# A change to a kernel

A Trainium2 kernel in raw Bass. Each change is traced through the code before it is run; then its result is given, and at the end why.

## The inputs

From the reference program:

~~~python
kernel_name = 'mk_perceiver_d2_seqx_r8_b15bf7'
~~~

The reference program's inputs, by name, type and shape:

~~~text
x: float32 [1, 64, 128]
ctx_1024: float32 [1, 6272, 128]
L0_xattn_Wq: float32 [128, 128]
L0_xattn_bq: float32 [128]
L0_xattn_Wk: float32 [128, 128]
L0_xattn_bk: float32 [128]
L0_xattn_Wv: float32 [128, 128]
L0_xattn_bv: float32 [128]
L0_xattn_Wo: float32 [128, 128]
L0_xattn_bo: float32 [128]
L0_attn_Wq: float32 [16, 64, 128]
L0_attn_bq: float32 [16, 64]
L0_attn_Wk: float32 [16, 64, 128]
L0_attn_bk: float32 [16, 64]
L0_attn_Wv: float32 [16, 64, 128]
L0_attn_bv: float32 [16, 64]
L0_attn_proj: float32 [1024, 128]
L0_ffn_router_w: float32 [128, 8]
L0_ffn_w1: float32 [8, 128, 128]
L0_ffn_w2: float32 [8, 128, 128]
L0_ffn_shared_gate_up: float32 [128, 256]
L0_ffn_shared_down: float32 [128, 128]
L0_ffn_shared_gate_w: float32 [128, 1]
L1_xattn_Wq: float32 [128, 128]
L1_xattn_bq: float32 [128]
L1_xattn_Wk: float32 [128, 128]
L1_xattn_bk: float32 [128]
L1_xattn_Wv: float32 [128, 128]
L1_xattn_bv: float32 [128]
L1_xattn_Wp: float32 [128, 128]
L1_xattn_bp: float32 [128]
L1_xattn_q_gamma: float32 [8]
L1_xattn_q_beta: float32 [8]
L1_xattn_k_gamma: float32 [8]
L1_xattn_k_beta: float32 [8]
L1_attn_qkv_w: float32 [384, 128]
L1_attn_qkv_b: float32 [384]
L1_attn_proj_w: float32 [128, 128]
L1_attn_proj_b: float32 [128]
L1_ffn_gate_w: float32 [128, 32]
L1_ffn_shared_gate_w: float32 [128, 256]
L1_ffn_shared_up_w: float32 [128, 256]
L1_ffn_shared_down_w: float32 [256, 128]
L1_ffn_routed_gate_w: float32 [32, 128, 256]
L1_ffn_routed_up_w: float32 [32, 128, 256]
L1_ffn_routed_down_w: float32 [32, 256, 128]
~~~

## The kernel

This version passes the check below. Parts that the changes do not touch are left out, as marked.

~~~python
from contextlib import ExitStack
import numpy as np
import concourse.bass as bass
from concourse import mybir
F32 = mybir.dt.float32
F32R = mybir.dt.float32r
U32 = mybir.dt.uint32
ALU = mybir.AluOpType
ACT = mybir.ActivationFunctionType
AX = mybir.AxisListType.X
P = 128
T = 64
D = 128
S = 6272
H = 16
DH = D // H
NG = 4
HG = H // NG
GC = HG * DH
GQ = HG * T
NT = S // P
BT = 4
NB = -(-NT // BT)
CW = BT * P
AUG = DH + 1
SH = 16
SD = 64
NP_ = SH // 2
E0, E1 = 8, 32
F0, F1 = 128, 256
EW = 3 * F1
EPS = 1e-5
XSCALE = DH ** -0.5
QROWS = 3 * GC
COPIES = P // GC
KC = [(0, 2), (2, 4), (4, 7), (7, 10), (10, NB)]
CTX_PIECES = [0, 512, 1536, 3072, 4608, S]
KEYS_AHEAD = 6
KEY_COPIES = (0, 1, 0)
SHIFT_ROWS = (3, 7)
STEPS_OF_GROUP = [[0]] + [[b, b + 1] for b in range(1, NB, 2)]
PROBS = 3
SCORE_BANKS = 3
ACC = 3
def halves(i):
    return [(t, min(t + 2, tiles(i))) for t in range(0, tiles(i), 2)]
def half_no(G, i, h=0):
    return G * HALVES + 2 * i + h
def slot_list():
    out = [("max", 1, 0), ("shift", 0, 0)]
    for g in range(1, NG):
        out += [("max", g, k) for k in range(1, NB)]
        if g + 1 < NG:
            out += [("max", g + 1, 0)]
        out += [("shift", g, 0)]
    return out
SLOTS = slot_list()
EARLY_SLOTS = 2
def slots_of_steps():
    out, at, blocks = [], EARLY_SLOTS, 0
    for g in range(NG):
        for step in STEPS_OF_GROUP:
            blocks += len(step)
            ahead = EARLY_SLOTS + 1 + -(-(NB + 1) * blocks // NB)
            upto = min(len(SLOTS) - (blocks < (NG - 1) * NB), ahead)
            out.append(list(range(at, upto)))
            at = upto
    assert at == len(SLOTS)
    return out
STEP_SLOTS = slots_of_steps()
READS_OF_LAYER = NB + len(SLOTS)
def uses_before(l):
    return l * READS_OF_LAYER + NB
STEPS = 2 * (NB + 1)
DONE = {"out": 4, "ln1": 6, "qk": 10, "v": 14, "probs": 16, "z": 16, "ln2": 18, "ffn": 24, "h": STEPS, "ln3": STEPS}
ACT_DONE = {"ln1": 4, "v": 10, "exp": 10, "ln2": 16, "ffn": 18, "ln3": STEPS}
HI_DONE = {"scores": 3, "z": 5, "h": 9, "y": 11}
def v_schedule(c):
    return range(c // 2 + 2, c // 2 + 3) if c in (-4, -2) else range(max(2, c + 2), min(NB, c + 3))
def v_bank(l, c):
    return 2 + c % 2 if l == 0 else c % 4
def width(c):
    return min(CW, S - c * CW)
def tiles(i):
    return min(BT, NT - i * BT)
HALVES = sum(len(halves(i)) for i in range(NB))
HE_CHUNKS = [(0, 2), (2, 8), (8, 16), (16, 24), (24, E1)]
FIRST = [("wk0", P, D), ("bk0", P, 1)]
EARLY = [("wv0", P, D), ("wq0x3", P, NG * QROWS), ("bq0x3", QROWS, NG), ("wo0", P, D)]
LATE = [("wqa", P, SH * SD), ("wka", P, SH * SD), ("wva", P, SH * SD), ("proja", P, NP_ * D),
        ("bqa", P, NP_), ("bka", P, NP_), ("bva", P, SH),
        ("w1", P, (E0 + 2) * F0), ("w2", P, E0 * D), ("sdown0", P, D), ("router0", P, E0 + 1)]
CONST = [("ident", P, P), ("avg", P, P), ("sel", P, 2 * AUG), ("fold", P, T), ("hmask", QROWS, HG),
         ("headmask", P, H), ("causal", P, T), ("iota", P, E1), ("cos", T, DH), ("sin", T, DH),
         ("qgb", QROWS, 2), ("kgb", P, 2), ("x", T, D)]
ROWS = [("bv0", T, D), ("bo0", T, D), ("bv1", T, D), ("bp1", T, D), ("bproj1", T, D), ("bqkv1", T, 3 * D)]
# ... lines 97 to 99 left out
PACKS = {"first": FIRST, "early": EARLY, "late": LATE, "const": CONST, "rows": ROWS, "small1": SMALL1, "raw1": RAW1, "tail1": TAIL1}
def words(pack):
    return sum(w for _, _, w in PACKS[pack])
NEAR = (3 * S - words("tail1")) // EW
assert (E1 - NEAR) * EW <= words("first") + words("early") + words("late")
def perceiver(nc, ctxT, packs, experts, out):
    with ExitStack() as ctx:
        def sb(name, shape, dt=F32):
            return ctx.enter_context(nc.sbuf_tensor(name, shape, dt))
        def sem(name):
            return ctx.enter_context(nc.semaphore(name))
        ps = ctx.enter_context(nc.psum_tensor("ps", [P, 8, 512], F32))
        arena = sb("arena", [P, 3 * S])
        ctx_sb, khi, klo = arena[:, 0:S], arena[:, S:2 * S], arena[:, 2 * S:3 * S]
        kst = sb("kst", [P, 2, S], F32R)
        qst = sb("qst", [P, NG, GQ], F32R)
        vaug = sb("vaug", [P, NT, H, AUG])
        prob = sb("prob", [P, PROBS, BT * GQ])
# ... lines 118 to 124 left out
        spread = sb("spread", [P, P])
# ... lines 126 to 134 left out
        mx = sb("mx", [P, 2, NB])
        mneg = sb("mneg", [P, 2])
        mhl = sb("mhl", [P, 2, GC])
# ... lines 138 to 143 left out
        view = {}
# ... lines 145 to 153 left out
        ident = view["ident"]
        yT = yT2[:, 0:T]
# ... lines 156 to 158 left out
        q_a, q_b, q_d, q_n = (scratch[:, k * GQ:(k + 1) * GQ] for k in range(4))
# ... lines 160 to 163 left out
        SL = (E0 + 2) // 2
# ... lines 165 to 170 left out
        def expert(e):
            return arena[:, e * EW:(e + 1) * EW] if e < NEAR else w0[:, (e - NEAR) * EW:(e - NEAR + 1) * EW]
# ... lines 173 to 189 left out
        max_read = sem("max_read")
        shift_cols = sem("shift_cols")
        shift_ready = sem("shift_ready")
        scores_done = sem("scores_done")
        exp_done = sem("exp_done")
# ... lines 195 to 206 left out
        def nth(tag):
            return int(tag[2:]) + 1
        def ev(name):
            if name not in once:
                once[name] = sem(name)
            return once[name]
        block = ctx.enter_context(nc.Block())
        @block.sync
        def _(sp):
            def load(pack):
                t, at = base[pack]
                rmax = max(r for _, r, _ in PACKS[pack])
                sp.dma_start(t[0:rmax, at:at + words(pack)], packs[pack][0:rmax, :]).then_inc(in_pack[pack], 16)
            def stack(l, g, k):
                G = NG * l + g
                b0, b1 = KC[k]
                a, b = b0 * CW, min(b1 * CW, S)
                sp.wait_ge(k_split, l * NB + min(b1, NB))
                if G >= 2:
                    sp.wait_ge(scores_done, half_no(G - 2, 0) + min(2 * b1, HALVES))
                else:
                    sp.wait_ge(ones_set, G + 1)
                for c, low in enumerate(KEY_COPIES):
                    sp.dma_start(kst[c:P:COPIES, G % 2, a:b].bitcast(F32),
                                 (klo if low else khi)[g * GC:(g + 1) * GC, a:b]).then_inc(in_stack[G % 2][k], 16)
            def load_experts(i, e0, e1):
                t, at = (arena, e0 * EW) if e0 < NEAR else (w0, (e0 - NEAR) * EW)
                sp.dma_start(t[:, at:at + (e1 - e0) * EW], experts[:, e0 * EW:e1 * EW]).then_inc(in_exp[i], 16)
            def ctx_piece(i):
                a, b = CTX_PIECES[i], CTX_PIECES[i + 1]
                sp.dma_start(ctx_sb[:, a:b], ctxT[:, a:b]).then_inc(in_ctx[i], 16)
            load("first")
            for i in range(len(in_ctx)):
# ... lines 240 to 251 left out
            for g in (2, 3):
                for k in range(len(KC)):
                    stack(0, g, k)
            sp.wait_ge(ev("l1_weights"), 1)
            load("late")
            for g in range(2):
# ... lines 258 to 260 left out
            load_experts(1, NEAR, E1)
            sp.wait_ge(v_set, 2 * NB)
            first = S // EW
            load_experts(0, 0, first)
# ... lines 265 to 267 left out
            for s in range(2):
                for k in range(len(KC)):
                    sp.wait_ge(in_stack[s][k], 48 * 4)
            load("tail1")
            load_experts(2, first, NEAR)
            sp.wait_ge(ev("out_ready"), 1)
            sp.dma_start(out, x).then_inc(out_stored, 16)
            sp.wait_ge(out_stored, 16)
        @block.gpsimd
        def _(pool):
            cols = kst[:, 0, :].bitcast(F32)
            nc.gpsimd.memset(cols[:, 0:2 * S // 3], 1.0)
            pool.wait_ge(ln_y, 1)
            nc.gpsimd.memset(cols[:, 2 * S // 3:S], 1.0).then_inc(ones_set, 1)
            pool.wait_ge(ones_set, 1)
            nc.gpsimd.memset(vaug[:, :, :, DH], 1.0).then_inc(v_ones, 1)
            pool.wait_ge(v_ones, 1)
            pool.wait_ge(q_ready, 1)
            nc.gpsimd.memset(kst[:, 1, :].bitcast(F32), 1.0).then_inc(ones_set, 1)
            pool.wait_ge(ones_set, 2)
            pool.wait_ge(av_done, NG * NB)
            nc.gpsimd.memset(flat[:, 0:1024], 0.0).then_inc(ev("qbd_zero"), 1)
            pool.wait_ge(ev("qbd_zero"), 1)
            nc.gpsimd.memset(qst[0:GC, :, :].bitcast(F32), 0.0).then_inc(ev("shift_zero"), 1)
            pool.wait_ge(ev("shift_zero"), 1)
            for c in range(NB):
                a, b = c * CW, c * CW + width(c)
                pool.wait_ge(k_rstd, c + 1)
                nc.gpsimd.tensor_tensor(klo[:, a:b], klo[:, a:b], khi[:, a:b], ALU.mult).then_inc(k_scaled, 1)
        @block.scalar
        def _(act):
            n = [0]
            def link(ins):
                n[0] += 1
                ins.then_inc(act_step, 1)
                act.wait_ge(act_step, n[0])
            act.dma_start(consts[:, :], packs["const"]).then_inc(in_pack["const"], 16)
            nc.scalar.preload_act_table_set("natural_log_exp_and_others")
            def v_out(l, c):
                k = tiles(c)
                act.wait_ge(v_proj, l * NB + c + 1)
                nc.scalar.activation(vaug[:, BT * c:BT * c + k, :, 0:DH],
                                     ps[:, v_bank(l, c), 0:k * D].rearrange("p (t h d) -> p t h d", t=k, h=H),
                                     ACT.Copy).then_inc(v_set, 1)
            def keys0(c):
                a, b = c * CW, c * CW + width(c)
                act.wait_ge(k_proj, c + 1)
                nc.scalar.activation(khi[:, a:b].bitcast(F32R), ps[:, c % 2, 0:width(c)], ACT.Identity,
                                     bias=view["bk0"]).then_inc(k_full, 1)
            key_step = [0]
            def keys_until(n):
                for step in range(key_step[0], n):
                    c = step // 2
                    if step % 2 == 0 and c < NB:
                        a, b = c * CW, c * CW + width(c)
                        act.wait_ge(k_proj, NB + c + 1)
                        nc.scalar.activation(klo[:, a:b], ps[:, c % 2, 0:width(c)], ACT.Identity, bias=bk1g[:, 0:1],
                                             scale=view["kgb"][:, 0:1])
                        nc.scalar.activation(khi[:, a:b], ps[:, c % 2, 0:width(c)], ACT.Square,
                                             bias=bk1c[:, 0:1]).then_inc(k_sq, 1)
                    if step % 2 and c >= 1:
                        v = (c - 1) % 2
                        a, b = (c - 1) * CW, (c - 1) * CW + width(c - 1)
                        act.wait_ge(k_var, c)
                        link(nc.scalar.activation(khi[:, a:b], ps[:, 2 + v, 0:b - a], ACT.Ln, bias=eps_col[:, 0:1]))
                        nc.scalar.activation(khi[:, a:b], khi[:, a:b], ACT.Exp, scale=-0.5).then_inc(k_rstd, 1)
                    key_step[0] = step + 1
            def exps(l):
                for g in range(NG):
                    for i in range(NB):
                        G = NG * l + g
                        B = G * NB + i
                        if B >= PROBS:
                            act.wait_ge(av_done, B - PROBS + 1)
                        for h, (t0, t1) in enumerate(halves(i)):
                            n = half_no(G, i, h)
                            act.wait_ge(scores_done, n + 1)
                            nc.scalar.activation(prob[:, B % PROBS, t0 * GQ:t1 * GQ],
                                                 ps[:, n % SCORE_BANKS, 0:(t1 - t0) * GQ],
                                                 ACT.Exp, scale=XSCALE).then_inc(exp_done, 1)
            def norm_std(tag):
                act.wait_ge(ln_var, nth(tag))
                link(nc.scalar.activation(lnv[:, 0:1], mv[:, 1:2], ACT.Ln, bias=eps_col[0:T, 0:1]))
                nc.scalar.activation(rstd[:, 0:1], lnv[:, 0:1], ACT.Exp, scale=-0.5).then_inc(ln_std, 1)
            act.wait_ge(ev("eps_set"), 1)
            norm_std("ln0")
            act.wait_ge(in_pack["first"], 16)
            for c in range(-KEYS_AHEAD, NB):
                if c + KEYS_AHEAD < NB:
# ... lines 357 to 359 left out
            exps(0)
            act.wait_ge(ev("l1_weights"), 1)
            for s in range(2):
                for k in range(len(KC)):
                    act.wait_ge(in_stack[s][k], 48 * 2)
            keys_until(ACT_DONE["ln1"])
            norm_std("ln1")
            keys_until(ACT_DONE["v"])
            act.wait_ge(ev("sa0_shifted"), 1)
            nc.scalar.activation(sa_s[:], sa_s[:], ACT.Exp, scale=SD ** -0.5).then_inc(ev("sa0_exp"), 1)
            keys_until(ACT_DONE["exp"])
            act.wait_ge(ev("sa0_v"), 1)
            nc.scalar.activation(sa_v[0:T, :], ps[0:T, 4:6, :].rearrange("p a b -> p (a b)"),
                                 ACT.Copy).then_inc(ev("sa0_vs"), 1)
# ... lines 374 to 408 left out
            nc.scalar.activation(f1_sig[:, 1, :], ps[0:T, 5, 0:F1], ACT.Tanh, scale=0.5).then_inc(ev("shared_tanh"), 1)
            act.wait_ge(ev("top1_score"), 1)
            act.wait_ge(ev("ffn1_gu"), 1)
            nc.scalar.activation(f1_sig[:, 0, :], ps[0:T, 4, 0:F1], ACT.Tanh, scale=stat[0:T, 11:12]).then_inc(ev("ffn1_sig"), 1)
        @block.vector
        def _(dve):
            n = [0]
            def link(ins):
                n[0] += 1
                ins.then_inc(dve_step, 1)
                dve.wait_ge(dve_step, n[0])
            V = nc.vector
            def norm(tag, copies=1):
                link(V.bn_stats(st6[:, :], x))
                V.bn_aggr(mv[:, :], st6[:, :]).then_inc(ln_var, 1)
                dve.wait_ge(ln_var, nth(tag))
                dve.wait_ge(ln_std, nth(tag))
                V.tensor_scalar(y[:, :], x, mv[:, 0:1], rstd[:, 0:1], ALU.subtract, ALU.mult).then_inc(ln_y, 1)
                dve.wait_ge(ln_ps, nth(tag))
                V.tensor_copy(yT2[:, 0:copies * T].rearrange("p (c t) -> p c t", t=T),
                              ps[:, 7, 0:T].unsqueeze(1).to_broadcast([P, copies, T])).then_inc(ln_yT, 1)
            def stack_queries(rows):
                V.tensor_copy(q_b.bitcast(F32R), rows)
                link(V.tensor_scalar(q_a, rows, qsel[:, 2:3], None, ALU.mult))
                for h in range(HG):
                    r = slice(h * GC, (h + 1) * GC)
                    last = V.scalar_tensor_tensor(qst[r, :, h * T:(h + 1) * T], q_b[r, :].rearrange("p (g q) -> p g q", g=NG),
                                                  qsel[r, COPIES:COPIES + 1], q_a[r, :].rearrange("p (g q) -> p g q", g=NG),
                                                  ALU.mult, ALU.add)
                last.then_inc(q_ready, 1)
            def max_pair(n, k):
                dve.wait_ge(max_made, n + 1)
                b0 = 4 + 2 * (n % 2)
                V.tensor_reduce(mx[:, :, k], ps[:, b0:b0 + 2, 0:width(k)], AX, ALU.max).then_inc(max_read, 1)
                if k == NB - 1:
                    shift(n + 1)
            def max_slot(l, s):
                kind, g, k = SLOTS[s]
                n = uses_before(l) + s
                if kind == "max":
                    max_pair(n, k)
                    return
                dve.wait_ge(max_made, n + 1)
                V.tensor_tensor(qst[0:GC, g, :], ps[0:GC, 4 + 2 * (n % 2), 0:GQ], qst[0:GC, g, :].bitcast(F32),
                                ALU.add).then_inc(shift_ready, 1)
                dve.wait_ge(shift_ready, NG * l + g + 1)
                dve.sem_inc(max_read, 1)
            def shift(reads):
                dve.wait_ge(max_read, reads)
                link(V.tensor_reduce(mneg[:, :], mx[:, :, :], AX, ALU.max))
                link(V.tensor_scalar(mneg[:, :], mneg[:, :], -1.0, None, ALU.mult))
                hi, lo = (mhl[:, :, r] for r in SHIFT_ROWS)
                link(V.tensor_copy(hi.bitcast(F32R), mneg[:, :]))
                V.tensor_tensor(lo.bitcast(F32R), mneg[:, :], hi, ALU.subtract).then_inc(shift_cols, 1)
            def copy_acc(G):
                dve.wait_ge(av_done, NB * (G + 1))
                if G >= 1:
                    dve.wait_ge(o_ready, G)
                V.tensor_copy(avsb[:, :], ps[:, ACC, 0:GQ]).then_inc(acc_copied, 1)
            key_step = [0]
            def keys_until(n):
                for c in range(key_step[0], min(n, NB)):
                    a, b = c * CW, c * CW + width(c)
                    dve.wait_ge(k_scaled, c + 1)
                    V.tensor_scalar(khi[:, a:b].bitcast(F32R), klo[:, a:b], view["kgb"][:, 1:2], None,
                                    ALU.add).then_inc(k_full, 1)
                    dve.wait_ge(k_full, NB + c + 1)
                    V.scalar_tensor_tensor(klo[:, a:b], klo[:, a:b], view["kgb"][:, 1:2], khi[:, a:b],
                                           ALU.add, ALU.subtract).then_inc(k_split, 1)
                    key_step[0] = c + 1
            def split(c):
                a, b = c * CW, c * CW + width(c)
                dve.wait_ge(k_full, c + 1)
                V.scalar_tensor_tensor(klo[:, a:b], ps[:, c % 2, 0:width(c)], view["bk0"], khi[:, a:b],
                                       ALU.add, ALU.subtract).then_inc(k_split, 1)
            def cross(l):
                G0 = NG * l
                for k in range(NB):
                    if l == 0 and k + KEYS_AHEAD < NB:
                        split(k + KEYS_AHEAD)
                    max_pair(l * READS_OF_LAYER + k, k)
                for s in range(EARLY_SLOTS):
                    max_slot(l, s)
                for n, slots in enumerate(STEP_SLOTS):
                    g, j = divmod(n, len(STEPS_OF_GROUP))
                    for s in slots:
                        max_slot(l, s)
                    if j == 0 and g >= 1:
                        copy_acc(G0 + g - 1)
                    if l == 0 and g == NG - 1 and j == 1:
                        dve.wait_ge(ev("l1_wkps"), 1)
                        V.tensor_copy(wk1c[:, :], ps[:, 7, 0:D])
                        V.tensor_copy(bk1c[:, :], ps[:, 7, D:D + 1])
                        V.tensor_tensor(bk1g[:, :], ps[:, 7, D:D + 1], view["kgb"][:, 0:1], ALU.mult)
                        V.tensor_copy(bq1c[:, :], ps[:, 7, D + 1:D + 2])
                        V.tensor_copy(qgb1[0:QROWS, :], view["qgb"])
                        V.tensor_copy(qgb1[QROWS:P, :], ps[QROWS:P, 7, D + 2:D + 4]).then_inc(ev("l1_wk"), 1)
                        dve.wait_ge(ev("l1_wqps"), 1)
                        V.tensor_copy(wq1c[:, :], ps[:, 5, 0:D]).then_inc(ev("l1_weights"), 1)
                copy_acc(G0 + NG - 1)
            def cross_out(l, bv, bo, tag):
                dve.wait_ge(o_ready, NG * (l + 1))
                o = ps[0:T, ACC, GQ:GQ + H * AUG].rearrange("p (h a) -> p h a", a=AUG)
                link(V.reciprocal(stat[0:T, 0:H], o[:, :, DH]))
                att = y[:, :].rearrange("p (h a) -> p h a", a=DH)
                link(V.tensor_tensor(att, o[:, :, 0:DH], stat[0:T, 0:H].unsqueeze(2).to_broadcast([T, H, DH]), ALU.mult))
                V.tensor_tensor(y[:, :], y[:, :], bv, ALU.add).then_inc(ev(f"{tag}_att"), 1)
                link(V.tensor_tensor(x, x, bo, ALU.add))
                dve.wait_ge(ev(f"{tag}_attps"), 1)
                V.tensor_copy(attT[:, :], ps[:, 6, 0:T]).then_inc(ev(f"{tag}_attT"), 1)
                dve.wait_ge(ev(f"{tag}_proj"), 1)
                link(V.tensor_tensor(x, ps[0:T, 6, 128:256], x, ALU.add))
            def shifted_scores(tag):
                s3 = sa_s[:].rearrange("p (j k) -> p j k", k=T)
                scores3 = ps[:, 6, :].rearrange("p (j k) -> p j k", k=T)
                dve.wait_ge(ev(f"{tag}_scores"), 1)
                link(V.tensor_reduce(stat[:, 0:8], scores3, AX, ALU.max))
                V.tensor_tensor(s3, scores3, stat[:, 0:8].unsqueeze(2).to_broadcast([P, 8, T]),
                                ALU.subtract).then_inc(ev(f"{tag}_shifted"), 1)
            def turned(tag, half):
                dve.wait_ge(ev(f"{tag}_pT"), half + 1)
                V.tensor_copy(sa_pT[0:T, half * 512:(half + 1) * 512], ps[0:T, 4 + half, :]).then_inc(ev(f"{tag}_pTs"), 1)
# ... lines 531 to 537 left out
            V.tensor_copy(spread.rearrange("p (j c) -> p j c", c=COPIES),
                          q_n[:, 0:GC].unsqueeze(2).to_broadcast([P, GC, COPIES])).then_inc(ev("spread"), 1)
            link(V.tensor_tensor(qsel[:, COPIES:], qsel[:, 0:1], qsel[:, 1:2], ALU.add))
            link(V.tensor_tensor(qsel[:, COPIES:], qsel[:, COPIES:], qsel[:, 2:3], ALU.subtract))
            norm("ln0")
            dve.wait_ge(in_pack["first"], 16)
            split(0)
            dve.wait_ge(in_pack["early"], 16)
            dve.wait_ge(ev("q0_ps"), 1)
            link(V.tensor_copy(q_n[:, T:T + 1], ps[:, 6, T:T + 1]))
            for g in range(NG):
                r = slice(g * GC, (g + 1) * GC)
                last = V.tensor_scalar(q_d[r, g * T:(g + 1) * T], ps[r, 6, 0:T], q_n[r, T:T + 1], None, ALU.add)
            last.then_inc(ev("q0_n"), 1)
            dve.wait_ge(ev("q0_rows"), 1)
            stack_queries(ps[:, 6, GQ:2 * GQ])
            for c in range(1, KEYS_AHEAD):
                split(c)
            cross(0)
# ... lines 557 to 566 left out
            V.tensor_tensor(sa_k[:].rearrange("p (j q) -> p j q", q=T), ps[:, 5, :].rearrange("p (j q) -> p j q", q=T),
                            view["bka"].unsqueeze(2).to_broadcast([P, NP_, T]), ALU.add).then_inc(ev("sa0_qk"), 1)
            keys_until(HI_DONE["scores"])
            shifted_scores("sa0")
# ... lines 571 to 580 left out
            V.tensor_tensor(sa_k[:].rearrange("p (h q) -> p h q", h=SH), ps[:, 6, :].rearrange("p (h q) -> p h q", h=SH),
                            view["bva"].unsqueeze(2).to_broadcast([P, SH, T // 2]), ALU.add).then_inc(ev("sa0_zT"), 1)
            dve.wait_ge(ev("sa0_proj"), 1)
            link(V.scalar_tensor_tensor(x, ps[0:T, 7, 0:D], SD ** -0.5, x, ALU.mult, ALU.add))
# ... lines 585 to 629 left out
                r = slice(g * GC, (g + 1) * GC)
                last = V.tensor_scalar(q_d[r, g * T:(g + 1) * T], q_n[r, 0:T], qgb1[r, 0:1], qgb1[r, 1:2], ALU.mult, ALU.add)
            last.then_inc(ev("q1_n"), 1)
            dve.wait_ge(ev("shift_zero"), 1)
            dve.wait_ge(ev("q1_rows"), 1)
            stack_queries(ps[:, 6, GQ:2 * GQ])
            cross(1)
# ... lines 637 to 647 left out
            link(V.tensor_tensor(r2[:, :, half:DH], qk[:, :, 0:half],
                                 view["sin"][:, half:DH].unsqueeze(1).to_broadcast([T, 2 * H, half]), ALU.mult))
            V.tensor_tensor(s1_r[:, 0:2 * D], s1_r[:, 0:2 * D], s1_r[:, 2 * D:4 * D], ALU.add).then_inc(ev("sa1_rope"), 1)
            link(V.tensor_tensor(x, x, view["bproj1"], ALU.add))
            dve.wait_ge(ev("sa1_qkT"), 1)
# ... lines 653 to 699 left out
            EC = 8
# ... lines 701 to 725 left out
        def _(pe):
            mm = nc.tensor.matmul
            def one(out_, lhsT, rhs, start=True, stop=True):
                return mm(out_, lhsT, rhs, start=start, stop=stop, skip_group_check=True)
            key_step = [0]
            def keys_until(n):
                for step in range(key_step[0], n):
                    c = step // 2
                    if step % 2 == 0 and c < NB:
                        key_chunk(1, c, wk1c[:, :])
                    if step % 2 and c >= 1:
                        var_chunk(c - 1)
                    key_step[0] = step + 1
            def yT_of(tag):
                pe.wait_ge(ln_y, nth(tag))
                nc.tensor.transpose(ps[:, 7, 0:T], y[:, :], ident[0:T, 0:T]).then_inc(ln_ps, 1)
                pe.wait_ge(ln_yT, nth(tag))
            def key_chunk(l, c, w):
                a, b = c * CW, c * CW + width(c)
                if l == 0:
                    for i in range(len(in_ctx)):
                        if CTX_PIECES[i] <= a < CTX_PIECES[i + 1]:
                            pe.wait_ge(in_ctx[i], 16)
                if c >= 2:
                    pe.wait_ge(k_split if l == 0 else k_sq, c - 1)
                one(ps[:, c % 2, 0:width(c)], w, ctx_sb[:, a:b]).then_inc(k_proj, 1)
            def var_chunk(c):
                a, b = c * CW, c * CW + width(c)
                pe.wait_ge(k_sq, c + 1)
                if c >= 2:
                    pe.wait_ge(k_rstd, c - 1)
                one(ps[:, 2 + c % 2, 0:width(c)], view["avg"], khi[:, a:b]).then_inc(k_var, 1)
            def v_chunk(l, c, w):
                ring = 2 if l == 0 else 4
                if c >= ring:
                    pe.wait_ge(v_set, l * NB + c + 1 - ring)
                for t in range(tiles(c)):
                    a = (BT * c + t) * P
                    last = one(ps[:, v_bank(l, c), t * D:(t + 1) * D], ctx_sb[:, a:a + P], w)
                last.then_inc(v_proj, 1)
            def stack_there(G, k):
                for j, (b0, b1) in enumerate(KC):
                    if b0 == k:
                        pe.wait_ge(in_stack[G % 2][j], 48 * (G // 2 + 1))
            def max_pair(n, G, k):
                stack_there(G, k)
                if n >= 2:
                    pe.wait_ge(max_read, n - 1)
                a, b = k * CW, k * CW + width(k)
                for p in range(2):
                    r = slice(p * P // 2, (p + 1) * P // 2)
                    last = one(ps[:, 4 + 2 * (n % 2) + p, 0:width(k)], qst[r, G % NG, p * P:(p + 1) * P], kst[r, G % 2, a:b])
                last.then_inc(max_made, 1)
            def max_slot(l, s):
                kind, g, k = SLOTS[s]
                n = uses_before(l) + s
                if kind == "max":
                    max_pair(n, NG * l + g, k)
                    return
                pe.wait_ge(shift_cols, NG * l + g + 1)
                pe.wait_ge(max_read, n - 1)
                for p in range(2):
                    last = one(ps[0:GC, 4 + 2 * (n % 2), p * P:(p + 1) * P], mhl[:, p, :], ident)
                last.then_inc(max_made, 1)
            def scores(G, i):
                if i == 0:
                    pe.wait_ge(shift_ready, G + 1)
                for h, (t0, t1) in enumerate(halves(i)):
                    n = half_no(G, i, h)
                    if n % (NG * HALVES) >= SCORE_BANKS:
                        pe.wait_ge(exp_done, n - SCORE_BANKS + 1)
                    for t in range(t0, t1):
                        a = (BT * i + t) * P
                        last = one(ps[:, n % SCORE_BANKS, (t - t0) * GQ:(t - t0 + 1) * GQ], kst[:, G % 2, a:a + P],
                                   qst[:, G % NG, :])
                    last.then_inc(scores_done, 1)
            def weighted(G, i):
                B = NB * G + i
                g = G % NG
                pe.wait_ge(exp_done, half_no(G, i) + len(halves(i)))
                if i == 0 and G >= 1:
                    pe.wait_ge(acc_copied, G)
                for p in range(2):
                    for t in range(tiles(i)):
                        h = HG * g + 2 * p
                        last = one(ps[32 * t:32 * t + 2 * AUG, ACC, p * P:(p + 1) * P],
                                   vaug[:, BT * i + t, h:h + 2, :].rearrange("p h a -> p (h a)"),
                                   prob[:, B % PROBS, t * GQ + p * P:t * GQ + (p + 1) * P],
                                   start=(i == 0 and p == 0), stop=(i == NB - 1))
                last.then_inc(av_done, 1)
            def gather(G):
                g = G % NG
                pe.wait_ge(acc_copied, G + 1)
                for h in range(HG):
                    c = GQ + (HG * g + h) * AUG
                    last = one(ps[0:T, ACC, c:c + AUG], avsb[:, h * T:(h + 1) * T],
                               view["sel"][:, (h % 2) * AUG:(h % 2 + 1) * AUG], start=False)
                last.then_inc(o_ready, 1)
            def cross(l):
                G0 = NG * l
                for s in range(EARLY_SLOTS):
                    max_slot(l, s)
                before = []
                for n, slots in enumerate(STEP_SLOTS):
                    g, j = divmod(n, len(STEPS_OF_GROUP))
                    here = [(G0 + g, i) for i in STEPS_OF_GROUP[j]]
                    left = list(slots)
                    for G, i in here:
                        scores(G, i)
                        if left:
                            max_slot(l, left.pop(0))
                    for s in left:
                        max_slot(l, s)
                    for G, i in before:
                        weighted(G, i)
                    if j == 1 and g >= 1:
                        gather(G0 + g - 1)
                    if l == 0 and g == NG - 1 and j == 1:
                        pe.wait_ge(in_pack["raw1"], 16)
                        pe.wait_ge(max_read, READS_OF_LAYER)
                        one(ps[:, 7, 0:D], view["wk1"], view["cen"])
                        one(ps[:, 7, D:D + 1], view["cen"], view["bk1"])
                        for q in range(NG):
                            one(ps[q * GC:(q + 1) * GC, 7, D + 1:D + 2], view["cen"][0:QROWS, 0:GC], view["bq1x3"][:, q:q + 1])
                        one(ps[QROWS:P, 7, D + 2:D + 4], ident[0:QROWS, 0:GC], view["qgb"]).then_inc(ev("l1_wkps"), 1)
                        one(ps[:, 5, 0:D], view["wq1"], view["cen"]).then_inc(ev("l1_wqps"), 1)
                    before = here
                for G, i in before:
                    weighted(G, i)
                gather(G0 + NG - 1)
            def cross_out(w, tag):
                pe.wait_ge(ev(f"{tag}_att"), 1)
                nc.tensor.transpose(ps[:, 6, 0:T], y[:, :], ident[0:T, 0:T]).then_inc(ev(f"{tag}_attps"), 1)
                pe.wait_ge(ev(f"{tag}_attT"), 1)
                one(ps[0:T, 6, 128:256], attT[:, :], w).then_inc(ev(f"{tag}_proj"), 1)
            def causal_mask():
                one(ps[:, 6, :], ident, view["causal"].unsqueeze(1).to_broadcast([P, 8, T]), stop=False)
            def turn_probs(tag, ready, steps=0):
                pe.wait_ge(ev(ready), 1)
                for j in range(8):
                    last = nc.tensor.transpose(ps[0:T, 4 + j // 4, (j % 4) * P:(j % 4 + 1) * P], sa_s[:, j * T:(j + 1) * T], ident)
                    if j % 4 == 3:
                        last.then_inc(ev(f"{tag}_pT"), 1)
                keys_until(steps)
                pe.wait_ge(ev(f"{tag}_pTs"), 2)
# ... lines 871 to 874 left out
            pe.wait_ge(in_pack["early"], 16)
            for g in range(NG):
                r = slice(g * GC, (g + 1) * GC)
                one(ps[r, 6, 0:T], view["wq0x3"][:, g * QROWS:g * QROWS + GC], yT[:, :])
            for g in range(NG):
                r = slice(g * GC, (g + 1) * GC)
                last = one(ps[r, 6, T:T + 1], ident[0:QROWS, 0:GC], view["bq0x3"][:, g:g + 1])
            last.then_inc(ev("q0_ps"), 1)
            for c in range(-KEYS_AHEAD, NB):
                if 0 < c + KEYS_AHEAD < NB:
                    key_chunk(0, c + KEYS_AHEAD, view["wk0"])
                if c == 1 - KEYS_AHEAD:
                    pe.wait_ge(ev("q0_n"), 1)
                    pe.wait_ge(ev("spread"), 1)
                    one(ps[:, 6, GQ:2 * GQ], spread[:, :], q_d).then_inc(ev("q0_rows"), 1)
                if c == 0:
                    pe.wait_ge(q_ready, 1)
                if c >= 0:
                    max_pair(c, 0, c)
                for v in v_schedule(c):
                    v_chunk(0, v, view["wv0"])
            pe.wait_ge(v_set, NB)
# ... lines 897 to 960 left out
            yT_of("ln3")
            one(ps[:, 6, 0:T], wq1c[:, :], yT[:, :]).then_inc(ev("q1_ps"), 1)
            pe.wait_ge(k_rstd, NB)
            v_chunk(1, 2, view["wv1"])
            pe.wait_ge(ev("q1_sq"), 1)
            one(ps[:, 6, T:2 * T], view["avg"], q_n[:, 0:T]).then_inc(ev("q1_var"), 1)
            v_chunk(1, 3, view["wv1"])
            pe.wait_ge(ev("q1_n"), 1)
            one(ps[:, 6, GQ:2 * GQ], spread[:, :], q_d).then_inc(ev("q1_rows"), 1)
            pe.wait_ge(q_ready, 2)
            for c in range(NB):
                max_pair(READS_OF_LAYER + c, NG, c)
                for v in range(4 + (NB - 4) * c // NB, 4 + (NB - 4) * (c + 1) // NB):
                    v_chunk(1, v, view["wv1"])
            pe.wait_ge(v_set, 2 * NB)
            cross(1)
            cross_out(view["wp1"], "x1")
            yT_of("ln4")
            pe.wait_ge(in_pack["tail1"], 16)
            one(ps[0:T, 4, 0:2 * D], yT[:, :], view["wqkv1"][:, 0:2 * D]).then_inc(ev("sa1_qkps"), 1)
            one(ps[0:T, 5, 0:D], yT[:, :], view["wqkv1"][:, 2 * D:3 * D]).then_inc(ev("sa1_vps"), 1)
            causal_mask()
            pe.wait_ge(ev("sa1_rope"), 1)
# ... lines 984 to 998 left out
            pe.wait_ge(ev("sa1_o"), 1)
            nc.tensor.transpose(ps[:, 6, 0:T], y[:, :], ident[0:T, 0:T]).then_inc(ev("sa1_oT"), 1)
            pe.wait_ge(ev("sa1_oTs"), 1)
            one(ps[0:T, 6, 128:256], attT[:, :], view["wproj1"]).then_inc(ev("sa1_proj"), 1)
# ... lines 1003 to 1039 left out
def _constants():
# ... lines 1041 to 1047 left out
    c["cen3"] = np.concatenate([np.tile(cen[:, g * GC:(g + 1) * GC], (1, 3)) for g in range(NG)], axis=1)
# ... lines 1049 to 1055 left out
    c["iota"] = np.tile(np.arange(E1, dtype=np.float32), (P, 1))
# ... lines 1057 to 1063 left out
def _blocks(w, n):
    return w.reshape(n, P, -1).transpose(1, 0, 2).reshape(P, -1)
def _layout(i):
    a = dict(_constants())
    rep = lambda v: np.broadcast_to(v[None, :], (T, v.shape[0]))
    g3 = lambda w: np.concatenate([np.tile(w[:, g * GC:(g + 1) * GC], (1, 3)) for g in range(NG)], axis=1)
    b3 = lambda b: np.tile(b.reshape(NG, GC).T, (3, 1))
# ... lines 1071 to 1077 left out
    a["bva"] = np.tile(i["L0_attn_bv"].T, (2, 1))
# ... lines 1079 to 1090 left out
    gb = np.stack([np.tile(i["L1_xattn_q_gamma"], H), np.tile(i["L1_xattn_q_beta"], H)], axis=1)
    a["qgb"] = gb[:QROWS]
    a["kgb"] = np.stack([np.tile(i["L1_xattn_k_gamma"], H), np.tile(i["L1_xattn_k_beta"], H)], axis=1)
# ... lines 1094 to 1100 left out
        at = 0
# ... lines 1102 to 1110 left out
def kernel(**inputs):
    import concourse.bacc as _bacc
    from concourse.bass_utils import run_bass_kernel_spmd as _run
    i = {k: np.asarray(v) for k, v in inputs.items()}
    ctxT, packs, experts = _layout(i)
    arrays = {"in_ctxT": ctxT, "in_experts": experts, **{"in_" + n: a for n, a in packs.items()}}
    nc = _bacc.Bacc("TRN2", target_bir_lowering=False, num_devices=1)
    aps = {n: nc.dram_tensor(n, a.shape, mybir.dt.from_np(a.dtype), kind="ExternalInput").ap() for n, a in arrays.items()}
    out = nc.dram_tensor("out", (T, D), F32, kind="ExternalOutput").ap()
    perceiver(nc, aps["in_ctxT"], {n: aps["in_" + n] for n in packs}, aps["in_experts"], out)
    r = _run(nc, [arrays], core_ids=[0])
    return r.results[0]["out"].reshape(1, T, D)
~~~

## The check

Each version is built for the chip and then run in the instruction-level simulator with its race detector on. The run must end, and the outputs must be finite and agree with the reference within bounds. A version can fail by a data race, a semaphore race, a deadlock, NaN or inf, wrong values, a read of memory that it has not written, or a refusal by the build. The simulator fills memory that was never written with NaN and refuses most reads of bytes that still belong to an earlier tile.

## Change 1, to the kernel above

~~~diff
--- before.py
+++ after.py
@@ -38,52 +38,42 @@
 KEYS_AHEAD = 6
 KEY_COPIES = (0, 1, 0)
 SHIFT_ROWS = (3, 7)
+HALF = P // 2
 STEPS_OF_GROUP = [[0]] + [[b, b + 1] for b in range(1, NB, 2)]
 PROBS = 3
-SCORE_BANKS = 3
-ACC = 3
-def halves(i):
-    return [(t, min(t + 2, tiles(i))) for t in range(0, tiles(i), 2)]
-def half_no(G, i, h=0):
-    return G * HALVES + 2 * i + h
-def slot_list():
-    out = [("max", 1, 0), ("shift", 0, 0)]
-    for g in range(1, NG):
-        out += [("max", g, k) for k in range(1, NB)]
-        if g + 1 < NG:
-            out += [("max", g + 1, 0)]
-        out += [("shift", g, 0)]
-    return out
-SLOTS = slot_list()
-EARLY_SLOTS = 2
-def slots_of_steps():
-    out, at, blocks = [], EARLY_SLOTS, 0
-    for g in range(NG):
-        for step in STEPS_OF_GROUP:
-            blocks += len(step)
-            ahead = EARLY_SLOTS + 1 + -(-(NB + 1) * blocks // NB)
-            upto = min(len(SLOTS) - (blocks < (NG - 1) * NB), ahead)
-            out.append(list(range(at, upto)))
-            at = upto
-    assert at == len(SLOTS)
-    return out
-STEP_SLOTS = slots_of_steps()
-READS_OF_LAYER = NB + len(SLOTS)
-def uses_before(l):
-    return l * READS_OF_LAYER + NB
+MAX_BANKS = (4, 5, 7)
+ACC = 6
+def slots_of_group(g):
+    if g + 1 == NG:
+        return [None] * 2 * len(STEPS_OF_GROUP)
+    out = [("max", g + 1, k) for k in range(2, NB)]
+    out += [("max", g + 2, 0), ("max", g + 2, 1)] if g + 2 < NG else [None, None]
+    return out + [("shift", g + 1, 0)]
+EARLY_SLOTS = [("max", 1, 0), ("max", 1, 1), ("shift", 0, 0)]
+SLOTS = EARLY_SLOTS + [slot for g in range(NG) for slot in slots_of_group(g)]
+def uses(slots):
+    return sum(2 if slot[0] == "max" else 1 for slot in slots if slot)
+USES_OF_LAYER = 2 * NB + uses(SLOTS)
+def slot_no(l, s):
+    made = NB + sum(1 for slot in SLOTS[:s] if slot)
+    of_layer = NB + sum(1 for slot in SLOTS if slot)
+    return l * of_layer + made, l * USES_OF_LAYER + 2 * NB + uses(SLOTS[:s])
+def chunk_no(l, k):
+    return slot_no(l, 0)[0] - NB + k, l * USES_OF_LAYER + 2 * k
 STEPS = 2 * (NB + 1)
 DONE = {"out": 4, "ln1": 6, "qk": 10, "v": 14, "probs": 16, "z": 16, "ln2": 18, "ffn": 24, "h": STEPS, "ln3": STEPS}
 ACT_DONE = {"ln1": 4, "v": 10, "exp": 10, "ln2": 16, "ffn": 18, "ln3": STEPS}
 HI_DONE = {"scores": 3, "z": 5, "h": 9, "y": 11}
 def v_schedule(c):
-    return range(c // 2 + 2, c // 2 + 3) if c in (-4, -2) else range(max(2, c + 2), min(NB, c + 3))
+    done = [0, 0, 1, 1, 2, 2] + [2 + min(6, -(-2 * n // 3)) + max(0, 3 * (n - 8) // 4) for n in range(NB)] + [NB]
+    at = c + KEYS_AHEAD
+    return range(done[at - 1] if at else 0, done[at] if c + 1 < NB else NB)
 def v_bank(l, c):
     return 2 + c % 2 if l == 0 else c % 4
 def width(c):
     return min(CW, S - c * CW)
 def tiles(i):
     return min(BT, NT - i * BT)
-HALVES = sum(len(halves(i)) for i in range(NB))
 HE_CHUNKS = [(0, 2), (2, 8), (8, 16), (16, 24), (24, E1)]
 FIRST = [("wk0", P, D), ("bk0", P, 1)]
 EARLY = [("wv0", P, D), ("wq0x3", P, NG * QROWS), ("bq0x3", QROWS, NG), ("wo0", P, D)]
@@ -223,7 +213,7 @@
                 a, b = b0 * CW, min(b1 * CW, S)
                 sp.wait_ge(k_split, l * NB + min(b1, NB))
                 if G >= 2:
-                    sp.wait_ge(scores_done, half_no(G - 2, 0) + min(2 * b1, HALVES))
+                    sp.wait_ge(scores_done, NB * (G - 2) + b1)
                 else:
                     sp.wait_ge(ones_set, G + 1)
                 for c, low in enumerate(KEY_COPIES):
@@ -288,8 +278,10 @@
             pool.wait_ge(av_done, NG * NB)
             nc.gpsimd.memset(flat[:, 0:1024], 0.0).then_inc(ev("qbd_zero"), 1)
             pool.wait_ge(ev("qbd_zero"), 1)
-            nc.gpsimd.memset(qst[0:GC, :, :].bitcast(F32), 0.0).then_inc(ev("shift_zero"), 1)
-            pool.wait_ge(ev("shift_zero"), 1)
+            for p in range(2):
+                nc.gpsimd.memset(qst[p * HALF:p * HALF + GC, :, p * P + T:(p + 1) * P].bitcast(F32),
+                                 0.0).then_inc(ev("shift_zero"), 1)
+                pool.wait_ge(ev("shift_zero"), p + 1)
             for c in range(NB):
                 a, b = c * CW, c * CW + width(c)
                 pool.wait_ge(k_rstd, c + 1)
@@ -339,12 +331,10 @@
                         B = G * NB + i
                         if B >= PROBS:
                             act.wait_ge(av_done, B - PROBS + 1)
-                        for h, (t0, t1) in enumerate(halves(i)):
-                            n = half_no(G, i, h)
-                            act.wait_ge(scores_done, n + 1)
-                            nc.scalar.activation(prob[:, B % PROBS, t0 * GQ:t1 * GQ],
-                                                 ps[:, n % SCORE_BANKS, 0:(t1 - t0) * GQ],
-                                                 ACT.Exp, scale=XSCALE).then_inc(exp_done, 1)
+                        act.wait_ge(scores_done, B + 1)
+                        b0, w = 2 * (B % 2), tiles(i) * P
+                        nc.scalar.activation(prob[:, B % PROBS, :].rearrange("p (u c) -> p u c", u=2)[:, :, 0:w],
+                                             ps[:, b0:b0 + 2, 0:w], ACT.Exp, scale=XSCALE).then_inc(exp_done, 1)
             def norm_std(tag):
                 act.wait_ge(ln_var, nth(tag))
                 link(nc.scalar.activation(lnv[:, 0:1], mv[:, 1:2], ACT.Ln, bias=eps_col[0:T, 0:1]))
@@ -436,22 +426,26 @@
                                                   qsel[r, COPIES:COPIES + 1], q_a[r, :].rearrange("p (g q) -> p g q", g=NG),
                                                   ALU.mult, ALU.add)
                 last.then_inc(q_ready, 1)
-            def max_pair(n, k):
+            def max_pair(n, u, k):
                 dve.wait_ge(max_made, n + 1)
-                b0 = 4 + 2 * (n % 2)
-                V.tensor_reduce(mx[:, :, k], ps[:, b0:b0 + 2, 0:width(k)], AX, ALU.max).then_inc(max_read, 1)
+                for p in range(2):
+                    V.reduce_max(mx[:, p, k:k + 1], ps[:, MAX_BANKS[(u + p) % 3], 0:width(k)], AX).then_inc(max_read, 1)
                 if k == NB - 1:
-                    shift(n + 1)
+                    shift(u + 2)
             def max_slot(l, s):
+                if SLOTS[s] is None:
+                    return
                 kind, g, k = SLOTS[s]
-                n = uses_before(l) + s
+                n, u = slot_no(l, s)
                 if kind == "max":
-                    max_pair(n, k)
+                    max_pair(n, u, k)
                     return
                 dve.wait_ge(max_made, n + 1)
-                V.tensor_tensor(qst[0:GC, g, :], ps[0:GC, 4 + 2 * (n % 2), 0:GQ], qst[0:GC, g, :].bitcast(F32),
-                                ALU.add).then_inc(shift_ready, 1)
-                dve.wait_ge(shift_ready, NG * l + g + 1)
+                for p in range(2):
+                    r, c = slice(p * HALF, p * HALF + GC), slice(p * P, (p + 1) * P)
+                    V.tensor_tensor(qst[r, g, c], ps[r, MAX_BANKS[u % 3], 0:P], qst[r, g, c].bitcast(F32),
+                                    ALU.add).then_inc(shift_ready, 1)
+                dve.wait_ge(shift_ready, 2 * (NG * l + g + 1))
                 dve.sem_inc(max_read, 1)
             def shift(reads):
                 dve.wait_ge(max_read, reads)
@@ -486,13 +480,13 @@
                 for k in range(NB):
                     if l == 0 and k + KEYS_AHEAD < NB:
                         split(k + KEYS_AHEAD)
-                    max_pair(l * READS_OF_LAYER + k, k)
-                for s in range(EARLY_SLOTS):
+                    max_pair(*chunk_no(l, k), k)
+                for s in range(len(EARLY_SLOTS)):
                     max_slot(l, s)
-                for n, slots in enumerate(STEP_SLOTS):
+                for n in range(NG * len(STEPS_OF_GROUP)):
                     g, j = divmod(n, len(STEPS_OF_GROUP))
-                    for s in slots:
-                        max_slot(l, s)
+                    for s in range(2):
+                        max_slot(l, len(EARLY_SLOTS) + 2 * n + s)
                     if j == 0 and g >= 1:
                         copy_acc(G0 + g - 1)
                     if l == 0 and g == NG - 1 and j == 1:
@@ -630,7 +624,7 @@
                 r = slice(g * GC, (g + 1) * GC)
                 last = V.tensor_scalar(q_d[r, g * T:(g + 1) * T], q_n[r, 0:T], qgb1[r, 0:1], qgb1[r, 1:2], ALU.mult, ALU.add)
             last.then_inc(ev("q1_n"), 1)
-            dve.wait_ge(ev("shift_zero"), 1)
+            dve.wait_ge(ev("shift_zero"), 2)
             dve.wait_ge(ev("q1_rows"), 1)
             stack_queries(ps[:, 6, GQ:2 * GQ])
             cross(1)
@@ -767,42 +761,45 @@
                 for j, (b0, b1) in enumerate(KC):
                     if b0 == k:
                         pe.wait_ge(in_stack[G % 2][j], 48 * (G // 2 + 1))
-            def max_pair(n, G, k):
+            def max_pair(n, u, G, k):
                 stack_there(G, k)
-                if n >= 2:
-                    pe.wait_ge(max_read, n - 1)
+                if u >= 2:
+                    pe.wait_ge(max_read, u - 1)
                 a, b = k * CW, k * CW + width(k)
                 for p in range(2):
-                    r = slice(p * P // 2, (p + 1) * P // 2)
-                    last = one(ps[:, 4 + 2 * (n % 2) + p, 0:width(k)], qst[r, G % NG, p * P:(p + 1) * P], kst[r, G % 2, a:b])
+                    r = slice(p * HALF, (p + 1) * HALF)
+                    last = one(ps[:, MAX_BANKS[(u + p) % 3], 0:width(k)], qst[r, G % NG, p * P:(p + 1) * P], kst[r, G % 2, a:b])
                 last.then_inc(max_made, 1)
             def max_slot(l, s):
+                if SLOTS[s] is None:
+                    return
                 kind, g, k = SLOTS[s]
-                n = uses_before(l) + s
+                n, u = slot_no(l, s)
                 if kind == "max":
-                    max_pair(n, NG * l + g, k)
+                    max_pair(n, u, NG * l + g, k)
                     return
                 pe.wait_ge(shift_cols, NG * l + g + 1)
-                pe.wait_ge(max_read, n - 1)
+                pe.wait_ge(max_read, u - 2)
                 for p in range(2):
-                    last = one(ps[0:GC, 4 + 2 * (n % 2), p * P:(p + 1) * P], mhl[:, p, :], ident)
+                    last = one(ps[p * HALF:p * HALF + GC, MAX_BANKS[u % 3], 0:P], mhl[:, p, :], ident)
                 last.then_inc(max_made, 1)
             def scores(G, i):
+                B = NB * G + i
                 if i == 0:
-                    pe.wait_ge(shift_ready, G + 1)
-                for h, (t0, t1) in enumerate(halves(i)):
-                    n = half_no(G, i, h)
-                    if n % (NG * HALVES) >= SCORE_BANKS:
-                        pe.wait_ge(exp_done, n - SCORE_BANKS + 1)
-                    for t in range(t0, t1):
-                        a = (BT * i + t) * P
-                        last = one(ps[:, n % SCORE_BANKS, (t - t0) * GQ:(t - t0 + 1) * GQ], kst[:, G % 2, a:a + P],
-                                   qst[:, G % NG, :])
-                    last.then_inc(scores_done, 1)
+                    pe.wait_ge(shift_ready, 2 * (G + 1))
+                if B % (NG * NB) >= 2:
+                    pe.wait_ge(exp_done, B - 1)
+                for t in range(tiles(i)):
+                    a = (BT * i + t) * P
+                    for p in range(2):
+                        r = slice(p * HALF, (p + 1) * HALF)
+                        last = one(ps[:, 2 * (B % 2) + p, t * P:(t + 1) * P], kst[r, G % 2, a:a + P],
+                                   qst[r, G % NG, p * P:(p + 1) * P])
+                last.then_inc(scores_done, 1)
             def weighted(G, i):
                 B = NB * G + i
                 g = G % NG
-                pe.wait_ge(exp_done, half_no(G, i) + len(halves(i)))
+                pe.wait_ge(exp_done, B + 1)
                 if i == 0 and G >= 1:
                     pe.wait_ge(acc_copied, G)
                 for p in range(2):
@@ -810,7 +807,7 @@
                         h = HG * g + 2 * p
                         last = one(ps[32 * t:32 * t + 2 * AUG, ACC, p * P:(p + 1) * P],
                                    vaug[:, BT * i + t, h:h + 2, :].rearrange("p h a -> p (h a)"),
-                                   prob[:, B % PROBS, t * GQ + p * P:t * GQ + (p + 1) * P],
+                                   prob[:, B % PROBS, p * BT * P + t * P:p * BT * P + (t + 1) * P],
                                    start=(i == 0 and p == 0), stop=(i == NB - 1))
                 last.then_inc(av_done, 1)
             def gather(G):
@@ -823,26 +820,23 @@
                 last.then_inc(o_ready, 1)
             def cross(l):
                 G0 = NG * l
-                for s in range(EARLY_SLOTS):
+                for s in range(len(EARLY_SLOTS)):
                     max_slot(l, s)
                 before = []
-                for n, slots in enumerate(STEP_SLOTS):
+                for n in range(NG * len(STEPS_OF_GROUP)):
                     g, j = divmod(n, len(STEPS_OF_GROUP))
                     here = [(G0 + g, i) for i in STEPS_OF_GROUP[j]]
-                    left = list(slots)
+                    max_slot(l, len(EARLY_SLOTS) + 2 * n)
                     for G, i in here:
                         scores(G, i)
-                        if left:
-                            max_slot(l, left.pop(0))
-                    for s in left:
-                        max_slot(l, s)
+                    max_slot(l, len(EARLY_SLOTS) + 2 * n + 1)
                     for G, i in before:
                         weighted(G, i)
                     if j == 1 and g >= 1:
                         gather(G0 + g - 1)
                     if l == 0 and g == NG - 1 and j == 1:
                         pe.wait_ge(in_pack["raw1"], 16)
-                        pe.wait_ge(max_read, READS_OF_LAYER)
+                        pe.wait_ge(max_read, USES_OF_LAYER)
                         one(ps[:, 7, 0:D], view["wk1"], view["cen"])
                         one(ps[:, 7, D:D + 1], view["cen"], view["bk1"])
                         for q in range(NG):
@@ -890,7 +884,7 @@
                 if c == 0:
                     pe.wait_ge(q_ready, 1)
                 if c >= 0:
-                    max_pair(c, 0, c)
+                    max_pair(*chunk_no(0, c), 0, c)
                 for v in v_schedule(c):
                     v_chunk(0, v, view["wv0"])
             pe.wait_ge(v_set, NB)
@@ -969,8 +963,8 @@
             one(ps[:, 6, GQ:2 * GQ], spread[:, :], q_d).then_inc(ev("q1_rows"), 1)
             pe.wait_ge(q_ready, 2)
             for c in range(NB):
-                max_pair(READS_OF_LAYER + c, NG, c)
-                for v in range(4 + (NB - 4) * c // NB, 4 + (NB - 4) * (c + 1) // NB):
+                max_pair(*chunk_no(1, c), NG, c)
+                for v in range(4 + (NB - 6) * c // NB, 4 + (NB - 6) * (c + 1) // NB if c + 1 < NB else NB):
                     v_chunk(1, v, view["wv1"])
             pe.wait_ge(v_set, 2 * NB)
             cross(1)
~~~

### Trace

1. The hunks, in order.
   - Constants: `HALF` is 64, `MAX_BANKS = (4, 5, 7)`, `ACC` moves from PSUM bank 3 to 6. Slot tables and use counts are rebuilt. `v_schedule` is rewritten.
   - SP `stack`: the `scores_done` threshold now counts blocks.
   - Pool: two smaller memsets of `qst`, and `shift_zero` reaches 2.
   - ACT `exps`: one Exp per block, reading two banks, with a new layout in `prob`.
   - DVE: `max_pair` becomes two `reduce_max`, `max_read` counts bank uses, and the shift is added on partitions 0:32 and 64:96. `cross` has a new slot walk, and the `shift_zero` wait is 2.
   - PE: `max_pair`, `max_slot`, `scores`, `weighted`, `cross`, the `USES_OF_LAYER` wait, and the layer-1 value chunks.

2. Slot tables. NB=13, NG=4, and `STEPS_OF_GROUP` has 7 steps. For g=0 and 1, `slots_of_group` gives 11 + 2 + 1 = 14 entries. For g=2 it gives 11 + two None + shift = 14, and for g=3 it gives 14 None. This equals 2 slots per step. Uses are 26 chunk uses + 39·2 + 4 = 108 per layer, and `of_layer` is 13+43=56. DVE and PE walk the same indices, so `max_made` targets agree.

3. Ring of three banks. Can PE overwrite an unread bank? A pair at u uses banks u%3 and (u+1)%3, last held by uses u-3 and u-2. `pe.wait_ge(max_read, u - 1)` covers uses 0..u-2. A shift at u needs use u-3 and waits for u-2. First trips: u=0 takes 4,5. u=2 takes 7,4 after one read. u=4 takes 5,7 after three. Layer 1 starts at u=108, banks 4,5, threshold 107. Row tiles 0:64 and 64:128 always go to different banks within a pair, and a bank is reused only after its read. This holds.

4. `shift(u + 2)`: both reduces increment, so u+2 means all of the group's `mx` landed. `max(g+2,0)` and `(g+2,1)` overwrite `mx` columns only after the linked reduce in `shift`. `mhl` is rewritten only at k=12 of the next group, whose `max_made` wait follows PE's earlier shift matmuls. Closed.

5. Shift rows. PE writes `ps[p*64:p*64+32, bank, 0:128]` from `mhl[:, p, :]`. The two outputs lie in quadrants 0 and 2, and the Trainium skill's PSUM page makes the zero region per bank and quadrant, so neither start disturbs the other. DVE adds with one PSUM and one SBUF input, all at partition 0 or 64. Rows 3, 7, 67 and 71 are c=3 of the stride-4 stack, where `kst` stays 1.0. Each half of the split score contraction therefore has its own shift rows. `shift_ready` rises by 2 per group, matching `2 * (G + 1)`.

6. Reset before layer 1. Old shifts sit in rows 0:32, cols 0:128 and rows 64:96, cols 128:256. The memsets clear cols 64:128 and 192:256. `stack_queries` rewrites 0:64 (h=0) and 128:192 (h=2). Pool waits for all `av_done` of layer 0, and DVE waits for 2. The fourth selector's zero is set in omitted lines, but rows 67 and 71 already met `kst` = 1 before. The bytes are covered.

7. Key stack. Does SP overwrite `kst` early? G=2, k=0 waits for `scores_done` 2. Blocks 0 and 1 of G=0 are then read, and group 0's max reads precede them on PE. `max(2,0)` is index 11, step 5, after scores of block 10. `max(2,10)` in group 1, step 4, needs 13 scores, available. There is no cycle.

8. Scores and Exp. Block B writes banks 2(B%2) and +1, one row tile per bank. B=2 waits `exp_done` 1, a middle B=20 waits 19, and B=51 waits 50. B=52 skips the wait but follows `v_set` 2·NB and the layer-0 drain. Exp B needs `av_done` B-2. At step [B, B+1], weighted B-3 is already issued, so PE is not blocked. At the first scores, keys' readers of banks 0,1 are covered by `shift_ready`, and values' reader of 2,3 by `v_set` NB.

9. `prob` layout. ACT writes u·512 + column, w=512 normally and 128 for block 12. `weighted` reads `p * BT * P + t * P`, the same offset, within 1024. Closed.

10. Value schedule. The list is 0,0,1,1,2,2,2,3,4,4,5,6,6,7,8,8,9,10,11,13. The final iteration takes 10..12. Every chunk appears once and in order. Chunk 12 waits for ACT's output of chunk 10. The ACT loop is partly left out. Layer 1 runs 4..9, then 10..12 at c=12. Nothing is skipped.

11. Bank 7 for the layer-1 weights: `USES_OF_LAYER` = 108 is met by the shift of group 3 in group 2's last step. DVE reaches that before waiting on `l1_wkps`. No hang there.

12. `ACC` at bank 6, ordering. `stack_queries` reads bank 6 before `q_ready`, which PE waits for. `copy_acc` and `gather` alternate through `acc_copied` and `o_ready`. `cross_out` transposes into bank 6 only after the `att` event, past DVE's linked reads. Ordering is sound.

13. `ACC` at bank 6, contents. `V.tensor_copy(avsb[:, :], ps[:, ACC, 0:GQ])` reads all 128 partitions, 256 columns. `weighted` writes `ps[32 * t:32 * t + 2 * AUG, ...]`, partitions 32t..32t+17 only. Who wrote partitions 18..31 of each quadrant?
   - Before: bank 3 received odd value chunks, `ps[:, v_bank(l, c), ...]`, full 128×512, so leftovers were finite.
   - Now bank 6 shows `ps[r, 6, 0:T]`, column T, and `ps[:, 6, GQ:2 * GQ]`. Columns 65..255 have no printed writer. The old max pairs filled bank 6; the new ones use 4, 5 and 7.
   - A start matmul clears bits, not data, and any bits it sets on idle partitions leave data untouched.

14. Consequence. The unwritten words are NaN. `gather` multiplies `avsb[:, h * T:(h + 1) * T]` over all 128 partitions by `sel`. Even where `sel` is zero for those rows, 0·NaN is NaN, so `o`, `y` and `x` would be NaN. PE's opening lines and DVE's opening lines are left out; a full write of bank 6 there would remove this. The diff adds none, and the old bank 3 needed none.

15. Weighing. Slots, rings, thresholds, layouts and schedules close. The moved accumulator reads words in bank 6 with no printed writer, on every schedule, at the first `copy_acc(0)`. The forecast is NaN reaching the layer-0 attention output, tempered by the omitted preambles.

Verdict before the run: it produces NaN or inf (chance of passing: 30 in 100).

### Result

The version read memory that it had not written, or went out of bounds.

~~~text
RuntimeError: Attempt to read data for psum tensor ps (id: 1) accessed memory that's partially uninitialized
~~~

## Trying a fix

Step 13 already finds it: the uninitialized `ps` read is likely `copy_acc(0)` taking 128 partitions of `ps[:, ACC, 0:GQ]`, with `ACC = 6` unfilled outside the `weighted` outputs. The repair tried here supplies finite words there before `weighted`, keeping bank 6.

~~~diff
--- before.py
+++ after.py
@@ -545,4 +545,5 @@
             last.then_inc(ev("q0_n"), 1)
             dve.wait_ge(ev("q0_rows"), 1)
+            link(V.memset(ps[:, ACC, 0:GQ], 0.0))
             stack_queries(ps[:, 6, GQ:2 * GQ])
             for c in range(1, KEYS_AHEAD):
~~~

After `q0_rows`, PE has finished its query work in bank 6, and DVE has read columns 0:T. The linked memset fills 0:GQ and precedes `q_ready`, which PE awaits before `weighted`. Query rows in GQ:2 * GQ stay intact, and start matmuls still clear the written bits. Layer 1 inherits finite words. Remaining risks are an uninitialized read in the omitted lines, or a later race or wrong value that the first message hid. Chance of passing: 83 in 100.

The patched version passed the check.

The run confirms that the missing words lay in `ps[:, ACC, 0:GQ]`; it does not name the reader, and the patched version was not run on a chip. "unfilled outside the `weighted` outputs" is too wide: the query matmuls had filled columns 0 to 64. The patch cures the fault and keeps all of change 1. It gives up one DVE instruction and its linked wait ahead of the first `q_ready`. The code shows no second place to mend.

## Why change 1 failed

The rule that decides the case comes from the check: a read of PSUM words that nothing has written is refused, even where a later product might drop them.

Before the change, the odd value chunks protected these lines. They wrote all 128 partitions and 512 columns of bank 3, so the rows that `weighted` leaves out held finite leftovers.

On a chip, the Trainium skill's PSUM page says that data persists from earlier kernels and reads 0.0 in a fresh process. Finite leftovers would vanish if `sel` is zero there, but a NaN would not. `sel` is left out, so harm is unclear.

The trace in hindsight. The forecast was right about the place and the cause, but not about the symptom. Step 13 decided it.

Steps 14 and 15 say "`o`, `y` and `x` would be NaN" and "NaN reaching the layer-0 attention output". The simulator instead refused the read, likely at `copy_acc(0)`, before `gather` could multiply anything.

The patched version adds nothing but a fill of columns 0 to 255 and its wait, and passes. So the left-out opening lines had not written all of that rectangle. Step 6 on the fourth selector and step 10 on the ACT loop rested on left-out lines. The counts recompute: 108 uses, 56 results per layer, and the value schedule ending in 10..12.

To carry over. When an accumulator moves to another PSUM bank and is copied out whole while its matmuls write only some of the copied partitions, check which earlier instructions in the new bank write the remaining rows over all of the copied columns.
